# A change to a kernel

A Trainium2 kernel in raw Bass. Each change is traced through the code before it is run; then its result is given, and at the end why.

## The inputs

From the reference program:

~~~python
kernel_name = 'mk_audio_tower_d1_tok_audfeat512_r4_6028d5'
~~~

The reference program's inputs, by name, type and shape:

~~~text
x: float32 [8, 375, 128]
L0_tok_W: float32 [128, 640]
L0_tok_b: float32 [128]
L0_tok_gamma: float32 [128]
L0_tok_beta: float32 [128]
L0_attn_in_proj_w: float32 [512, 128]
L0_attn_x_proj_w: float32 [33, 256]
L0_attn_dt_w: float32 [256, 1]
L0_attn_dt_b: float32 [256]
L0_attn_conv_w: float32 [256, 1, 3]
L0_attn_conv_b: float32 [256]
L0_attn_A_log: float32 [256, 16]
L0_attn_D_param: float32 [256]
L0_attn_out_w: float32 [128, 256]
L0_attn_ln_g: float32 [256]
L0_attn_ln_b: float32 [256]
L0_ffn_w1: float32 [64, 128, 256]
L0_ffn_b1: float32 [64, 256]
L0_ffn_w2: float32 [64, 256, 128]
L0_ffn_b2: float32 [64, 128]
L0_ffn_router_w: float32 [128, 64]
L0_ffn_router_b: float32 [64]
~~~

## The kernel

This version passes the check below. Parts that the changes do not touch are left out, as marked.

~~~python
import math
from contextlib import ExitStack
import numpy as np
import concourse.bass as bass
from concourse import mybir
F32 = mybir.dt.float32
F16 = mybir.dt.float16
BF16 = mybir.dt.bfloat16
ALU = mybir.AluOpType
ACT = mybir.ActivationFunctionType
AX = mybir.AxisListType
P = 128
SEQS, FRAMES, DIM = 8, 375, 128
TAPS = 5
T = FRAMES - TAPS + 1
TOKENS = SEQS * T
INNER, HALVES = 256, 2
STATES = 16
EXPERTS, HIDDEN, TOPK = 64, 256, 42
EPS = 1e-5
BIAS = 32
# ... lines 22 to 26 left out
PASSES = 6
WIDE = -(-TOKENS // PASSES)
PAD = PASSES * WIDE - TOKENS
FULL_TILES = WIDE // P
PART = WIDE - FULL_TILES * P
# ... lines 32 to 35 left out
GROUP = 8
GROUPS = EXPERTS // GROUP
# ... lines 38 to 40 left out
EARLY = 2
TOWER_IN = 16 * 13
FIRST_IN = 16 * 5
XSCALE, WSCALE = 16.0, 16.0
CSCALE = 1024.0
# ... lines 46 to 53 left out
def done(turn):
    return turn + 1 + BIAS
def build(nc, x, tok_w, tok_b, gamma, beta, in_w, xproj_w, dt_w, dt_b, conv_w, conv_b, a_log, d_par,
          out_w, ln_g, ln_b, w1, b1, w2, b2, router_w, router_b, out):
    with ExitStack() as kept:
        def keep(name, shape, dt=F32):
            return kept.enter_context(nc.sbuf_tensor(name, shape, dt))
        hT = keep("hT", [P, TOKENS + PAD])
        ident = keep("ident", [P, P])
# ... lines 63 to 65 left out
        comb = keep("comb", [P, TOKENS + PAD], F16)
# ... lines 67 to 138 left out
def clear(nc, sems):
    nums = sorted(s.num for s in sems)
    first = nums[0]
    for at, num in enumerate(nums):
        if at + 1 == len(nums) or nums[at + 1] != num + 1:
            nc.gpsimd.sem_clear(range(first, num + 1))
            first = nums[min(at + 1, len(nums) - 1)]
    nc.all_engine_barrier()
def whole(nc, hT, ident, ones_ln, x_hi, x_lo, comb, consts, early, setup, dt_row, tower_in,
          loaded, first_in, w1, w2, out, begin):
    sems = []
    with ExitStack() as ctx:
# ... lines 151 to 155 left out
        def bank(name, shape=(P, 512)):
# ... lines 157 to 160 left out
        vec, rb, out_gT, out_bias, rw_neg, ones_row, ones_inner, eps, root_at, ln_scale, b2_hi, b2_lo, sel = (
# ... lines 162 to 203 left out
        yb, cen2, sq2 = (sb(n, [P, HALVES, T]) for n in ("yb", "cen2", "sq2"))
        yz, yn = yb, cen2
        rs2, cen3, sq3, rs3, xn3, lnv, step_2, r0_2, r0sq_2 = (
# ... lines 207 to 209 left out
        top, ssum, srec, wsum, wrec = (sb(n, [P, 3]) for n in ("top", "ssum", "srec", "wsum", "wrec"))
# ... lines 211 to 221 left out
        BUFS = 4
        W_GROUP = 4 * GROUP_COLS
        w_all = late("w_all", [P, GROUPS * W_GROUP], F16)
        m = [late(f"m{i}", [P, HALVES, WIDE]) for i in range(BUFS)]
        m_hi = [late(f"m_hi{i}", [P, HALVES, WIDE], F16) for i in range(BUFS)]
        m_lo = [late(f"m_lo{i}", [P, HALVES, WIDE], F16) for i in range(BUFS)]
        o_T = late("o_T", [P, WIDE])
        o_rows = late("o_rows", [P, FULL_TILES + 1, P])
        pair = [bank(f"pair{i}", (P, 2 * 512)) for i in range(2)]
        ysum = [bank(f"ysum{i}") for i in range(HALVES)]
# ... lines 232 to 240 stand in the diff
        z_bank, xp_bank, out_bank = post[:, HALVES * P:2 * HALVES * P], ysum[0], ysum[1]
        first_mean = [conv[0], conv[2]]
        first_x = [[conv[1], conv[3]], [ysum[0], ysum[1]]]
        first_z = [[conv[0], post], [post, pre]]
# ... lines 245 to 247 left out
        def sem(name):
            sems.append(ctx.enter_context(nc.semaphore(name)))
            return sems[-1]
        x_in = [sem(f"x_in{i}") for i in range(4)]
        w_in, vecs_in = sem("w_in"), sem("vecs_in")
        ident_ready, ones_ready = sem("ident_ready"), sem("ones_ready")
        flipped, flip_copied = sem("flipped"), sem("flip_copied")
        conv_ready, conv_out, stats_ready = sem("conv_ready"), sem("conv_out"), sem("stats_ready")
        bn_vector, bn_scalar = sem("bn_vector"), sem("bn_scalar")
        MOMENTS, VEPS, BN_PRODUCT, BN_STEP, BN_RSTD, BN_GAIN = range(1, 7)
        BN_LN, BN_R0, BN_R0SQ = range(1, 4)
        scaled, normed = sem("scaled"), sem("normed")
        xp_zeroed, pick_made, pick_ready = (sem(n) for n in ("xp_zeroed", "pick_made", "pick_ready"))
        tap_rows_ready, rw_ready = sem("tap_rows_ready"), sem("rw_ready")
        eps_ready, waited = sem("eps_ready"), sem("waited")
        zero_ready, a_capped_ready, a_exp_ready, a_neg_ready = (
            sem(n) for n in ("zero_ready", "a_capped_ready", "a_exp_ready", "a_neg_ready"))
        in_flipped, xp_flipped, out_flipped = sem("in_flipped"), sem("xp_flipped"), sem("out_flipped")
        in_copied, xp_copied, out_copied = sem("in_copied"), sem("xp_copied"), sem("out_copied")
        bias_summed, bias_ready = sem("bias_summed"), sem("bias_ready")
        pe_events = {n: sem(n) for n in (
# ... lines 269 to 271 left out
        act_events = {n: sem(n) for n in (
# ... lines 273 to 276 left out
        dve_events = {n: sem(n) for n in (
# ... lines 278 to 286 left out
        ev = {**pe_events, **act_events, **dve_events, **pool_events, **sp_events}
        def tokens(buf, b, at=0, n=T, parts=slice(0, P)):
# ... lines 289 to 297 left out
        def rsqrt_scalar(act, i, b, var):
# ... lines 299 to 302 left out
            if i == 3:
                act.activation(r0[i][:], lnv[:], ACT.Exp, scale=-0.5, bias=ln_scale[:]).then_inc(ev[f"r0_steps{i}"], 1)
            else:
                act.activation(r0[i][:], lnv[:], ACT.Exp, scale=-0.5).then_inc(ev[f"r0_steps{i}"], 1)
# ... lines 307 to 309 left out
        def rsqrt_vector(dve, i, b, var):
            dve.wait_ge(ev[f"r0_squared{i}"], done(b))
            dve.wait_ge(ev[f"rs{i}_ready"], done(b - 1))
            dve.scalar_tensor_tensor(out=step[i][:], in0=var, scalar=EPS, in1=r0sq[i][:],
                                     op0=ALU.add, op1=ALU.mult).then_inc(ev[f"vr_ready{i}"], 1)
        def newton_step(act, i, b):
            act.wait_ge(ev[f"vr_ready{i}"], done(b))
            act.activation(step[i][:], step[i][:], ACT.Identity, scale=-0.5, bias=root_at[:]).then_inc(ev[f"step_ready{i}"], 1)
        def make_root(eng, i, b, free, at):
            eng.wait_ge(ev[f"step_ready{i}"], done(b))
            eng.wait_ge(ev[free], at)
            eng.tensor_tensor(rs[i][:], step[i][:], r0[i][:], ALU.mult).then_inc(ev[f"rs{i}_ready"], 1)
        WHEN = {
# ... lines 323 to 326 left out
            "z_in1": 29, "raw3": 31, "silu": 31, "sum_up": 5, "gate": 4, "mean2": 6, "center2": 8, "sq2": 9,
            "var2": 8, "rsqrt2_scalar": 10, "rsqrt2_vector": 12, "newton2": 12, "root2": 11, "norm2": 12, "out_proj": 14, "residual": 17,
            "mean3": 15, "center3": 19, "sq3": 17, "var3": 19, "rsqrt3_scalar": 20, "rsqrt3_vector": 23, "newton3": 23, "root3": 24,
            "norm3": 24, "logits": 26, "x_high": 28, "x_low": 30, "top": 29, "exp": 26, "probs": 30, "exp_again": 29,
            "drop1": 31, "drop2": 32, "drop3": 33, "weights": 34, "cw_high": 33, "cw_low": 32, "comb_flip": 33, "comb_out": 34,
# ... lines 332 to 345 stand in the diff
            bank = in_bank(b)
            if hit(at, "mean1"):
                pe.wait_ge(normed, b + 1)
                if b == 2:
# ... lines 350 to 352 left out
                pe.matmul(bank[:, 0:T], ones_ln[:], tokens(hT, b), start=True, stop=True).then_inc(ev["mean1"], 1)
            if hit(at, "var1"):
                pe.wait_ge(ev["sq1_ready"], done(b))
                pe.matmul(bank[:, 0:T], ones_ln[:], sq1[:], start=True, stop=True).then_inc(ev["var1"], 1)
# ... lines 357 to 365 left out
            for h in range(HALVES):
                if hit(at, f"z_in{h}"):
                    pe.wait_ge(ev["raw_ready"], done(4 * b + 1 + h))
                    pe.matmul(bank[:, 0:T], z_T[:, h, :], xn1[:, 1:T + 1], start=True, stop=True).then_inc(ev["z_ready"], 1)
# ... lines 370 to 388 left out
        def in_scalar(act, b, at):
            bank = in_bank(b)
# ... lines 391 to 455 left out
        def in_vector(dve, b, at):
            bank = in_bank(b)
# ... lines 458 to 504 left out
            eng.tensor_tensor(yz[:], yb[:], zg[b % 3][:], ALU.mult).then_inc(ev["gated"], 1)
# ... lines 506 to 532 left out
        def sum_states(pe, b, s):
# ... lines 534 to 541 left out
            last.then_inc(ev["summed"], 1)
            if s == NS - 1:
                pe.wait_ge(ev["summed"], done(n))
# ... lines 545 to 556 left out
        def decays(act, b, s):
# ... lines 558 to 561 left out
            for h in range(HALVES):
                last = act.activation(dA[s % DEEP][:, h, 1:T], delta[q][:, h, 1:T], ACT.Exp, scale=a_neg[:, h, s:s + 1])
            last.then_inc(ev["dA_ready"], 1)
        def early_scalar(act, b, at):
            if hit(at, "early_high") and b < EARLY * SPLITS:
                if b == 0:
                    act.wait_ge(out_copied, 2)
                    act.wait_ge(bias_ready, 1)
# ... lines 570 to 577 stand in the diff
                grp, layer, i = b // SPLITS, b % SPLITS // 2, b % 2
                pool.wait_ge(early_scaled, b + 1)
                pool.tensor_tensor(split_part(1, grp, layer, i), staged(layer, i), split_part(0, grp, layer, i), ALU.subtract
                                   ).then_inc(early_lo, 1)
        def scan_scalar(act, b, s, beside):
            if s + AHEAD < NS:
                decays(act, b, s + AHEAD)
            elif b + 1 < SEQS:
# ... lines 586 to 593 left out
        def scan_vector(dve, b, s, beside):
# ... lines 595 to 600 left out
            dve.tensor_tensor(by_half, dx[q][:], by_half, ALU.mult).then_inc(ev["bx_ready"], 1)
# ... lines 602 to 610 left out
        def scan_gpsimd(pool, b, s, beside):
# ... lines 612 to 614 left out
            pool.wait_ge(ev[f"c_in{s % DEEP}"], 16 * (NS // DEEP * b + s // DEEP + 1) + BIAS)
            pool.wait_ge(ev["summed"], done(n - HC_DEEP))
# ... lines 617 to 619 left out
        def post_tensor(pe, b, at, when=WHEN):
            if hit(at, "mean2", when):
                pe.wait_ge(ev["gated"], done(b))
                if b == 0:
                    pe.wait_ge(ev["raw_ready"], done(4 * 2 + 3))
                pe.wait_ge(ev["comb_ready"], done(b - 1))
                for h in range(HALVES):
                    last = pe.matmul(post[:, 0:T], ones_inner[:], yz[:, h, :], start=(h == 0), stop=(h == 1))
                last.then_inc(ev["mean2"], 1)
            if hit(at, "var2", when):
                pe.wait_ge(ev["sq2_ready"], done(b))
                for h in range(HALVES):
                    last = pe.matmul(post[:, 0:T], ones_inner[:], sq2[:, h, :], start=(h == 0), stop=(h == 1))
                last.then_inc(ev["var2"], 1)
            if hit(at, "out_proj", when):
                pe.wait_ge(ev["yn_ready"], done(b))
                for h in range(HALVES):
                    last = pe.matmul(post[:, 0:T], out_gT[:, h, :], yn[:, h, :], start=(h == 0), stop=(h == 1))
                last.then_inc(ev["proj_ready"], 1)
            if hit(at, "mean3", when):
                pe.wait_ge(ev["h_ready"], done(b))
                pe.matmul(post[:, 0:T], ones_ln[:], tokens(hT, b), start=True, stop=True).then_inc(ev["mean3"], 1)
            if hit(at, "var3", when):
                pe.wait_ge(ev["sq3_ready"], done(b))
                pe.matmul(post[:, 0:T], ones_ln[:], sq3[:], start=True, stop=True).then_inc(ev["var3"], 1)
            if hit(at, "logits", when):
                pe.wait_ge(ev["xn3_ready"], done(b))
                for i, at in enumerate(ROUTE_AT):
                    pe.matmul(post[:, i * EXPERTS:(i + 1) * EXPERTS], xn3[:, at:at + P], rw_neg[:], start=True, stop=False)
                    last = pe.matmul(post[:, i * EXPERTS:(i + 1) * EXPERTS], ones_row[:], rb[:], start=False, stop=True)
                last.then_inc(ev["logits_ready"], 1)
            if hit(at, "comb_flip", when):
                pe.wait_ge(ev["cw_ready"], done(b))
                for i, at in enumerate(ROUTE_AT):
                    last = pe.transpose(post[:, at:at + P], cw[:, i, :, :].rearrange("p a e -> p (a e)"), ident[:])
                last.then_inc(ev["comb_flipped"], 1)
        def post_scalar(act, b, at, when=WHEN):
# ... lines 657 to 703 left out
        def post_vector(dve, b, at, when=WHEN):
# ... lines 705 to 752 left out
            if hit(at, "weights", when):
# ... lines 754 to 762 left out
                dve.scalar_tensor_tensor(out=cw[:, :, 0, :], in0=wm[:], scalar=CSCALE, in1=over_experts(wrec[:]),
                                         op0=ALU.mult, op1=ALU.mult).then_inc(ev["cw_big_ready"], 1)
        def post_gpsimd(pool, b, at, when=WHEN):
            if hit(at, "gate", when):
                make_gate(pool, b)
            if hit(at, "root2", when):
                make_root(pool, 2, b, "yn_ready", done(b - 1))
            if hit(at, "norm2", when):
                make_norm2(pool, b)
            if hit(at, "root3", when):
                make_root(pool, 3, b, "xn3_ready", done(b - 1))
            if hit(at, "norm3", when):
                make_norm3(pool, b)
            if hit(at, "x_low", when):
                pool.wait_ge(ev["xhi_ready"], done(b))
                pool.tensor_tensor(tokens(x_lo, b), xn3[:], tokens(x_hi, b), ALU.subtract).then_inc(ev["xlo_ready"], 1)
            if hit(at, "cw_low", when):
                pool.wait_ge(ev["cw_hi_ready"], done(b))
                pool.tensor_tensor(cw[:, :, 1, :], cw[:, :, 0, :], cw_hi[:], ALU.subtract).then_inc(ev["cw_ready"], 1)
        def steps(eng, in_stage, dt_stage, scan_stage, post_stage, b, early_stage=None):
            for s in range(NS):
                def beside(half):
# ... lines 785 to 797 left out
                    if b + 2 < SEQS:
                        in_stage(eng, b + 2, at)
                    if early_stage:
                        early_stage(eng, b, at)
                scan_stage(eng, b, s, beside)
# ... lines 803 to 810 stand in the diff
                eng.sem_inc(ev[name], BIAS + UNUSED.get(name, 0))
        def first_center(dve, b, cen):
            dve.wait_ge(ev["mean1"], done(b))
            dve.tensor_tensor(cen, tokens(hT, b), first_mean[b][:, 0:T], ALU.subtract).then_inc(ev["cen1_ready"], 1)
        def first_rsqrt_scalar(act, b, r0, r0sq):
# ... lines 816 to 818 left out
            act.activation(r0[:], lnv[:], ACT.Exp, scale=-0.5).then_inc(ev["r0_steps1"], 1)
            act.wait_ge(ev["r0_steps1"], done(2 * b + 1))
            act.activation(r0sq[:], r0[:], ACT.Square).then_inc(ev["r0_squared1"], 1)
        def first_norm(dve, b, cen, r0, r0sq, step, rs, xn):
            dve.wait_ge(ev["r0_squared1"], done(b))
            dve.scalar_tensor_tensor(out=step[:], in0=first_mean[b][:, 0:T], scalar=EPS, in1=r0sq[:],
                                     op0=ALU.add, op1=ALU.mult).then_inc(ev["vr_ready1"], 1)
            dve.wait_ge(ev["vr_ready1"], done(b))
            dve.scalar_tensor_tensor(out=rs[:], in0=step[:], scalar=-3.0, in1=r0[:],
                                     op0=ALU.add, op1=ALU.mult).then_inc(ev["rs1_ready"], 1)
            dve.wait_ge(ev["rs1_ready"], done(b))
            dve.scalar_tensor_tensor(out=xn[:, 1:T + 1], in0=cen, scalar=-0.5, in1=rs[:],
                                     op0=ALU.mult, op1=ALU.mult).then_inc(ev["xn1_ready"], 1)
# ... lines 832 to 841 left out
            last.then_inc(ev["xc_ready"], 1)
        def first_silu_z(act, b):
            for h in range(HALVES):
                act.wait_ge(ev["z_ready"], done(2 * b + h))
# ... lines 846 to 852 stand in the diff
        b2_hi_ready, b2_ready = sem("b2_hi_ready"), sem("b2_ready")
        up_ready = [sem(f"up{h}_ready") for h in range(HALVES)]
        cast_ready, gelu_done, m_ready = sem("cast_ready"), sem("gelu_done"), sem("m_ready")
        hi_ready, down_done = sem("hi_ready"), sem("down_done")
        lo_ready = {"dve": sem("dve_lo_ready"), "pool": sem("pool_lo_ready")}
        o_ready, o_flipped, rows_ready, stored = (
# ... lines 859 to 864 stand in the diff
        LAYERS = 2
        SPLITS = 2 * LAYERS
        def weight(part, layer, grp, j, h):
            return w_all[:, bass.ds(W_GROUP * grp + (2 * part + layer) * GROUP_COLS + (HALVES * j + h) * P, P)]
        def span(buf, b):
            return buf[:, bass.ds(b * WIDE, WIDE)]
        def wait_lo(eng, group, j):
            who = LO_ON[j % GROUP]
            per = LO_ON.count(who)
            eng.wait_ge(lo_ready[who], done(per * group + LO_ON[:j].count(who)))
        def wait_split(pe, grp, count):
            if grp < EARLY:
# ... lines 877 to 944 stand in the diff
                act.wait_ge(up_ready[h], done(n))
                act.activation(m[j % BUFS][:, h, :], up_bank[j % 2][h][:, 0:WIDE], ACT.Gelu, scale=1 / (XSCALE * WSCALE),
                               bias=b1_T[:, bass.ds(BLOCKS * grp + HALVES * j + h, 1)]).then_inc(gelu_done, 1)
        def high(act, n, j):
# ... lines 949 to 966 stand in the diff
                high(act, n, GROUP - 1)
        def staged(layer, i):
            return stage[i][:].rearrange("p (c k) -> p k c", k=BLOCKS) if layer == 0 else stage[i][:]
        def split_part(part, grp, layer, i):
            at = W_GROUP * grp + (2 * part + layer) * GROUP_COLS
# ... lines 972 to 1054 stand in the diff
        X_GROUPS, W_GROUPS = -(-ROW_TILES // 4), -(-TAPS // 4)
        LOAD_TILES = [(0, 4), (4, 12), (12, ROW_TILES - 1)]
        block = ctx.enter_context(nc.Block())
        @block.sync
        def _(sp):
            start(sp, sp_events)
            sp.dma_start(wrow[:], tok_w).then_inc(w_in, 16)
            for i, (a, z) in enumerate(LOAD_TILES):
# ... lines 1063 to 1067 left out
            for dst, src, into in later_loads:
                sp.dma_start(dst, src).then_inc(into, 16)
            def load(g, layer, i):
# ... lines 1071 to 1073 left out
                else:
                    sp.wait_ge(split_lo, at - 1 - EARLY * SPLITS)
                sp.dma_start(*weight_load(stage, w1, w2, g, layer, i)).then_inc(stage_in[i], 16)
            for b in range(SEQS):
# ... lines 1078 to 1080 left out
                sp.wait_ge(ev["c_stored"], 16 * (b + 1) + BIAS)
                for s in range(NS):
                    n = NS * b + s
                    sp.wait_ge(ev["hc_ready"], done(n - DEEP))
                    sp.dma_start(cs[s % DEEP][:], c_rows[q][s:s + 1, :].broadcast_to([P, T])).then_inc(ev[f"c_in{s % DEEP}"], 16)
# ... lines 1086 to 1088 left out
            sp.sem_inc(stored, BIAS)
# ... lines 1090 to 1092 left out
            def store(b, last_rows):
                sp.wait_ge(rows_ready, done(b))
                sp.dma_start(out_tokens[bass.ds(b * WIDE, FULL_TILES * P), :].rearrange("(n p) d -> p n d", p=P),
                             o_rows[:, 0:FULL_TILES, :]).then_inc(stored, 16)
# ... lines 1097 to 1103 left out
        def _(pool):
            start(pool, pool_events)
            pool.memset(ident[:], 0.0).then_inc(ident_ready, 1)
# ... lines 1107 to 1134 left out
            for i in range(2):
                pool.wait_ge(sel_made, i + 1)
                pool.affine_select(out=sel_raw[:], in_=sel_raw[:], compare_op=ALU.not_equal, fill=SELSCALE,
                                   base=-(EXPERTS - 1) - EXPERTS * i, pattern=[[1, EXPERTS]], channel_multiplier=1
                                   ).then_inc(sel_made, 1)
            pool.wait_ge(sel_made, 3)
            UNITS = P // GROUP
            for a, z in ((0, GROUP), (GROUP, EXPERTS)):
                pool.tensor_copy(sel[:, a * UNITS:z * UNITS].rearrange("p (e r) -> p e r", r=UNITS),
                                 sel_raw[:, a:z].unsqueeze(2).broadcast_to([P, z - a, UNITS])).then_inc(sel_ready, 1)
            for buf in (x_hi, x_lo, comb, hT):
# ... lines 1146 to 1152 stand in the diff
            start(pe, pe_events)
            for sm in (*up_ready, cast_ready, down_done, o_flipped):
                pe.sem_inc(sm, BIAS)
            pe.wait_ge(ident_ready, 2)
            pe.wait_ge(w_in, 16)
            for g in range(W_GROUPS):
                for k in range(4 * g, min(4 * g + 4, TAPS)):
                    last = pe.transpose(flip[g % 2][:, k % 4, :], wrow[:, k * DIM:(k + 1) * DIM], ident[:])
# ... lines 1161 to 1199 left out
            for b in range(2):
                pe.wait_ge(normed, b + 1)
                pe.matmul(first_mean[b][:, 0:T], ones_ln[:], tokens(hT, b), start=True, stop=True).then_inc(ev["mean1"], 1)
# ... lines 1203 to 1232 left out
                cast_states(pe, 0, st)
            run(pe, in_tensor, dt_tensor, scan_tensor, post_tensor)
            pe.wait_ge(sel_ready, 2)
            pe.wait_ge(b2_ready, 1)
            pe.wait_ge(padded, 4)
# ... lines 1238 to 1251 stand in the diff
        def _(act):
            start(act, act_events)
            for sm in (gelu_done, hi_ready, rows_ready):
                act.sem_inc(sm, BIAS)
            act.preload_act_table_set("natural_log_exp_and_others")
            for g in range(W_GROUPS):
                n = min(4, TAPS - 4 * g)
                act.wait_ge(flipped, g + 1)
                act.copy(wT[:, 4 * g:4 * g + n, :], flip[g % 2][:, 0:n, :]).then_inc(flip_copied, 1)
# ... lines 1261 to 1276 left out
            act.activation(bn_r0[:], bn_log[:], ACT.Exp, scale=-0.5).then_inc(bn_scalar, 1)
# ... lines 1278 to 1288 left out
            act.copy(z_T[:], z_bank.rearrange("p (n e) -> p n e", e=P)).then_inc(in_copied, 1)
# ... lines 1290 to 1297 left out
            act.wait_ge(first_in, FIRST_IN)
            act.copy(b2_hi[:], b2_in[:]).then_inc(b2_hi_ready, 1)
# ... lines 1300 to 1307 left out
            dt_scalar(act, 0, "dt_exp")
            dt_scalar(act, 0, "dt_rec")
            dt_scalar(act, 0, "dt_squares")
            act.wait_ge(a_neg_ready, 1)
# ... lines 1312 to 1327 stand in the diff
            for sm in (m_ready, lo_ready["dve"], o_ready):
                dve.sem_inc(sm, BIAS)
            dve.memset(xp_T[:], 0.0).then_inc(xp_zeroed, 1)
            for b in range(SEQS):
                if b == 5:
                    dve.wait_ge(tower_in, TOWER_IN)
                    for i in range(3):
                        for h in range(HALVES):
                            last = dve.tensor_scalar(tap_rows[:, i, h, :], in_rows[:, h, :], taps[:, h, i:i + 1], None, ALU.mult)
                    last.then_inc(tap_rows_ready, 1)
                    dve.tensor_scalar(a_capped[:], a_raw[:], A_LOG_CAP, None, ALU.min).then_inc(a_capped_ready, 1)
                    dve.tensor_scalar(rw_neg[:], rw[:], -1 / XSCALE, None, ALU.mult).then_inc(rw_ready, 1)
                dve.wait_ge(conv_out, b + 1)
                dve.bn_stats(stats[:, b, :], hT[:, b * T:(b + 1) * T]).then_inc(stats_ready, 1)
            dve.wait_ge(stats_ready, SEQS)
            dve.bn_aggr(mv[:], stats[:].rearrange("p b s -> p (b s)")).then_inc(bn_vector, 1)
            dve.wait_ge(bn_vector, MOMENTS)
            dve.tensor_scalar(veps[:], mv[:, 1:2], EPS, None, ALU.add).then_inc(bn_vector, 1)
            dve.wait_ge(bn_scalar, BN_R0SQ)
            dve.wait_ge(bn_vector, VEPS)
            dve.tensor_tensor(bn_step[:], bn_r0sq[:], veps[:], ALU.mult).then_inc(bn_vector, 1)
            dve.wait_ge(bn_vector, BN_PRODUCT)
            dve.tensor_scalar(bn_step[:], bn_step[:], -0.5, 1.5, ALU.mult, ALU.add).then_inc(bn_vector, 1)
            dve.wait_ge(bn_vector, BN_STEP)
            dve.tensor_tensor(rstd[:], bn_step[:], bn_r0[:], ALU.mult).then_inc(bn_vector, 1)
            dve.wait_ge(bn_vector, BN_RSTD)
            dve.wait_ge(vecs_in, 48)
            dve.tensor_tensor(gain[:], rstd[:], vecs[:, 1:2], ALU.mult).then_inc(bn_vector, 1)
            dve.wait_ge(bn_vector, BN_GAIN)
            def scale_bn(b):
                at = hT[:, b * T:(b + 1) * T]
                dve.tensor_scalar(at, at, mv[:, 0:1], gain[:, 0:1], ALU.subtract, ALU.mult).then_inc(scaled, 1)
# ... lines 1360 to 1382 left out
            dve.tensor_scalar(a_neg[:], a_exp[:], -1.0, None, ALU.mult).then_inc(a_neg_ready, 1)
# ... lines 1384 to 1387 left out
            dve.tensor_tensor(b2_lo[:], b2_in[:], b2_hi[:], ALU.subtract).then_inc(b2_ready, 1)
            dt_vector(dve, 0, "b_c_rest")
            dt_vector(dve, 0, "b_c_low")
            make_dt_s(dve, 0)
            make_series(dve, 0, 0)
# ... lines 1393 to 1407 stand in the diff
        "L0_ffn_router_w", "L0_ffn_router_b"]
_COLUMNS = ["L0_tok_b", "L0_tok_gamma", "L0_tok_beta", "L0_attn_dt_b", "L0_attn_conv_b", "L0_attn_D_param",
            "L0_attn_ln_g", "L0_attn_ln_b"]
def kernel(**inputs):
# ... lines 1412 to 1430 left out
~~~

## The check

Each version is built for the chip and then run in the instruction-level simulator with its race detector on. The run must end, and the outputs must be finite and agree with the reference within bounds. A version can fail by a data race, a semaphore race, a deadlock, NaN or inf, wrong values, a read of memory that it has not written, or a refusal by the build. The simulator fills memory that was never written with NaN and refuses most reads of bytes that still belong to an earlier tile. The race detector takes semaphore waits and drains, with what follows from them, as order. Queue order serves between TensorE's matmuls and transposes, except in the row-tile case below; on another engine it does not order a compute instruction's write after an earlier compute instruction's read, whatever the distance. It also counts as data races, when nothing orders them, two engines on one PSUM bank and 32-partition quadrant, reads included; two matmuls from different row tiles of one tiling mode into one bank and quadrant; and two Pool instructions in which different Q7 cores both read or both write the same 16 partitions, the cores being counted from each operand's start partition. A wait on an engine's compute instruction covers its earlier compute instructions. Most reads of SBUF or PSUM bytes last written under another tensor's name are refused, padding included.

## Change 1, to the kernel above

~~~diff
--- before.py
+++ after.py
@@ -232,9 +232,10 @@
         pre = bank("pre")
         post = bank("post")
         up_bank = [[pair[j][:, h * 512:(h + 1) * 512] for h in range(HALVES)] for j in range(2)]
-        cast = [pre, ysum[0]]
+        cast = [post, pre]
         y = ysum[1]
-        turned = post
+        turned = ysum[0]
+        opening_y = [ysum[1], ysum[0]]
         flip = [ysum[i][:].rearrange("p (a b) -> p a b", b=P) for i in range(2)]
         conv = [pair[i // 2][:, i % 2 * 512:(i % 2 + 1) * 512] for i in range(4)]
         tap_banks = [pre[:, 0:HALVES * P], pre[:, HALVES * P:2 * HALVES * P], post[:, 0:HALVES * P]]
@@ -332,14 +333,15 @@
             "early_high": 12, "early_low": 14,
         }
         TAIL = {
-            "sum_up": 0, "gate": 0, "mean2": 0, "center2": 2, "sq2": 3, "var2": 3, "rsqrt2_scalar": 5, "rsqrt2_vector": 5,
-            "newton2": 5, "root2": 5, "norm2": 5, "out_proj": 6, "residual": 7, "mean3": 7, "center3": 9, "sq3": 9,
-            "var3": 8, "rsqrt3_scalar": 10, "rsqrt3_vector": 10, "newton3": 12, "root3": 11, "norm3": 11, "logits": 12, "x_high": 14,
-            "x_low": 15, "top": 13, "exp": 14, "probs": 14, "exp_again": 15, "drop1": 15, "drop2": 16, "drop3": 16,
-            "weights": 16, "cw_high": 17, "cw_low": 15, "comb_flip": 15, "comb_out": 21,
+            "sum_up": 0, "gate": 0, "mean2": 3, "center2": 5, "sq2": 6, "var2": 6, "rsqrt2_scalar": 8, "rsqrt2_vector": 8,
+            "newton2": 8, "root2": 8, "norm2": 8, "out_proj": 9, "residual": 10, "mean3": 10, "center3": 12, "sq3": 12,
+            "var3": 11, "rsqrt3_scalar": 13, "rsqrt3_vector": 13, "newton3": 15, "root3": 14, "norm3": 14, "logits": 15, "x_high": 17,
+            "x_low": 18, "top": 16, "exp": 17, "probs": 17, "exp_again": 18, "drop1": 18, "drop2": 19, "drop3": 19,
+            "weights": 19, "cw_high": 20, "cw_low": 18, "comb_flip": 19, "comb_out": 24,
         }
+        LEFT = {"cw_high": 1, "comb_flip": 1, "comb_out": 3}
         def hit(at, name, when=WHEN):
-            return at == (name if isinstance(at, str) else when[name])
+            return at == (name if isinstance(at, str) else when.get(name))
         def in_bank(b):
             return post if b == 2 else pre
         def in_tensor(pe, b, at):
@@ -570,8 +572,8 @@
                     act.wait_ge(pick_ready, 1)
                     act.wait_ge(sel_ready, 2)
                     act.wait_ge(rw_ready, 1)
-                split_high(act, b // SPLITS, b % SPLITS // 2, b % 2)
-                act.wait_ge(split_hi[0], b + 1)
+                early_high(act, b // SPLITS, b % SPLITS // 2, b % 2)
+                act.wait_ge(early_hi, b + 1)
                 act.activation(stage[b % 2][:], stage[b % 2][:], ACT.Copy, scale=WSCALE).then_inc(early_scaled, 1)
         def early_gpsimd(pool, b, at):
             if hit(at, "early_low") and b < EARLY * SPLITS:
@@ -803,8 +805,12 @@
         def run(eng, in_stage, dt_stage, scan_stage, post_stage, early_stage=None):
             for b in range(SEQS):
                 steps(eng, in_stage, dt_stage, scan_stage, post_stage, b, early_stage)
+        def finish_routing(eng, post_stage):
             for at in range(2 * NS, 3 * NS):
                 post_stage(eng, SEQS - 2, at)
+        def chains(eng, post_stage, item):
+            post_stage(eng, SEQS - 2, item, LEFT)
+            post_stage(eng, SEQS - 1, item, TAIL)
         UNUSED = {"raw_ready": 2 * 2 * HALVES, "step_ready1": 2}
         def start(eng, events):
             for name in events:
@@ -846,7 +852,7 @@
                 last = act.activation(zg[b][:, h, :], first_z[b][h][:, 0:T], ACT.Silu)
             last.then_inc(ev["zg_ready"], 1)
         stage_in = [sem(f"stage{i}_in") for i in range(2)]
-        split_hi, split_lo = [sem(f"split{i}_hi") for i in range(2)], sem("split_lo")
+        early_hi, split_hi, split_lo = sem("early_hi"), sem("split_hi"), sem("split_lo")
         padded = sem("padded")
         early_scaled, early_lo = sem("early_scaled"), sem("early_lo")
         sel_made, sel_ready = sem("sel_made"), sem("sel_ready")
@@ -859,6 +865,8 @@
             sem("o_ready"), sem("o_flipped"), sem("rows_ready"), sem("stored"))
         UP_AHEAD = 3
         POST_GROUP = 5
+        OPENING = [(0, 0), (1, 0), (0, 1), (1, 1), *((grp, p) for grp in range(2, GROUPS) for p in range(2))]
+        ONE_CAST = 6
         LAST = NS * SEQS - 1
         LO_ON = ["dve", "pool", "pool", "pool"] * 2
         STORES = 2
@@ -877,68 +885,95 @@
                 pe.wait_ge(early_lo, SPLITS * grp + count)
             else:
                 pe.wait_ge(split_lo, SPLITS * (grp - EARLY) + count)
-        def spread(pe, b, grp, u):
-            n = EXPERTS * b + GROUP * grp
-            pe.wait_ge(m_ready, done(n - GROUP - 1))
-            pe.matmul(cast[u][:, 0:WIDE], sel[:, bass.ds(P * grp, P)], span(comb, b), start=True, stop=True).then_inc(cast_ready, 1)
-        def up(pe, b, grp, j):
-            n = EXPERTS * b + GROUP * grp + j
+        def cast_bank(k):
+            return pre if k < ONE_CAST else cast[k % 2]
+        def spread(pe, b, grp, k, bank):
+            if isinstance(k, int) and k < ONE_CAST:
+                pe.wait_ge(m_ready, done(GROUP * k - 1))
+            elif isinstance(k, int) and k == ONE_CAST:
+                pe.wait_ge(ev["comb_ready"], done(SEQS - 1))
+            else:
+                pe.wait_ge(m_ready, done(GROUP * k - GROUP - 1))
+            pe.matmul(bank[:, 0:WIDE], sel[:, bass.ds(P * grp, P)], span(comb, b), start=True, stop=True).then_inc(cast_ready, 1)
+        def up(pe, b, grp, j, n):
             for h in range(HALVES):
                 pe.wait_ge(gelu_done, done(2 * (n - 2) + h))
                 w_h, w_l = (weight(part, 0, grp, j, h) for part in range(2))
                 pe.matmul(up_bank[j % 2][h][:, 0:WIDE], w_h, span(x_hi, b), start=True, stop=False)
                 pe.matmul(up_bank[j % 2][h][:, 0:WIDE], w_h, span(x_lo, b), start=False, stop=False)
                 pe.matmul(up_bank[j % 2][h][:, 0:WIDE], w_l, span(x_hi, b), start=False, stop=True).then_inc(up_ready[h], 1)
-        def down(pe, b, grp, j, last):
-            n = EXPERTS * b + GROUP * grp + j
-            pe.wait_ge(hi_ready, done(n))
-            wait_lo(pe, GROUPS * b + grp, j)
+        def down(pe, k, grp, j, last, into):
+            pe.wait_ge(hi_ready, done(GROUP * k + j))
+            wait_lo(pe, k, j)
             for h in range(HALVES):
                 w_h, w_l = (weight(part, 1, grp, j, h) for part in range(2))
-                pe.matmul(y[:, 0:WIDE], w_h, m_hi[j % BUFS][:, h, :], start=False, stop=False)
-                pe.matmul(y[:, 0:WIDE], w_h, m_lo[j % BUFS][:, h, :], start=False, stop=False)
-                mm = pe.matmul(y[:, 0:WIDE], w_l, m_hi[j % BUFS][:, h, :], start=False, stop=last and h == HALVES - 1)
+                pe.matmul(into[:, 0:WIDE], w_h, m_hi[j % BUFS][:, h, :], start=False, stop=False)
+                pe.matmul(into[:, 0:WIDE], w_h, m_lo[j % BUFS][:, h, :], start=False, stop=False)
+                mm = pe.matmul(into[:, 0:WIDE], w_l, m_hi[j % BUFS][:, h, :], start=False, stop=last and h == HALVES - 1)
             mm.then_inc(down_done, 1)
-        def tensor_start(pe, b):
-            pe.wait_ge(o_ready, done(b - 1))
-            pe.matmul(y[:, 0:WIDE], b2_hi[:], span(comb, b), start=True, stop=False)
-            pe.matmul(y[:, 0:WIDE], b2_lo[:], span(comb, b), start=False, stop=False)
-        def turn_back(pe, b):
+        def tensor_start(pe, b, into):
+            pe.matmul(into[:, 0:WIDE], b2_hi[:], span(comb, b), start=True, stop=False)
+            pe.matmul(into[:, 0:WIDE], b2_lo[:], span(comb, b), start=False, stop=False)
+        def turn_back(pe, b, into=turned):
             pe.wait_ge(o_ready, done(b))
             pe.wait_ge(rows_ready, done(b - 1))
             for i, (a, z) in enumerate(OUT_TILES):
-                last = pe.transpose(turned[0:z, i * P:(i + 1) * P], o_T[:, a:a + z], ident[:])
+                last = pe.transpose(into[0:z, i * P:(i + 1) * P], o_T[:, a:a + z], ident[:])
             last.then_inc(o_flipped, 1)
-        def tensor_group(pe, b, grp, u, first, tail, end, between=None):
+        def tensor_opening(pe):
+            for k, (grp, p) in enumerate(OPENING):
+                for j in range(GROUP):
+                    to_k, to_j = (k, j + UP_AHEAD) if j + UP_AHEAD < GROUP else (k + 1, j + UP_AHEAD - GROUP)
+                    to_grp, to_p = OPENING[to_k] if to_k < len(OPENING) else (0, 2)
+                    if to_j == 0:
+                        if to_p == 0:
+                            wait_split(pe, to_grp, 2)
+                        if to_k == 2:
+                            pe.wait_ge(ev["xlo_ready"], done(SEQS - 2))
+                        if to_k == len(OPENING):
+                            pe.wait_ge(ev["xlo_ready"], done(SEQS - 1))
+                        if to_k >= ONE_CAST:
+                            spread(pe, to_p, to_grp, to_k, cast_bank(to_k))
+                    up(pe, to_p, to_grp, to_j, GROUP * to_k + to_j)
+                    if to_j == 1 and 0 < to_k < ONE_CAST:
+                        spread(pe, to_p, to_grp, to_k, cast_bank(to_k))
+                    if j == 0 and grp == 0:
+                        tensor_start(pe, p, opening_y[p])
+                    if p == 0 and j % (GROUP // 2) == 0:
+                        wait_split(pe, grp, 3 + j // (GROUP // 2))
+                    down(pe, k, grp, j, grp == GROUPS - 1 and j == GROUP - 1, opening_y[p])
+                    chains(pe, post_tensor, GROUP * k + j)
+                    if k == len(OPENING) - 1 and j == 2:
+                        turn_back(pe, 0, opening_y[0])
+        def tensor_group(pe, b, grp, u, tail, end, between=None):
+            k = GROUPS * b + grp
             for j in range(GROUP):
                 ahead = j + UP_AHEAD
                 if not (tail and end and ahead >= GROUP):
                     to_b, to_grp, to_j = b, grp, ahead
                     if ahead >= GROUP:
                         to_b, to_grp, to_j = (b + 1, 0, ahead - GROUP) if tail else (b, grp + 1, ahead - GROUP)
-                    if first and not (tail and ahead >= GROUP) and to_j == 0:
-                        wait_split(pe, to_grp, 2)
-                    if first and tail and to_j == 0:
-                        pe.wait_ge(ev["xlo_ready"], done(SEQS - 1))
-                        pe.wait_ge(ev["comb_ready"], done(SEQS - 1))
+                    to_k = GROUPS * to_b + to_grp
                     if to_j == 0:
-                        spread(pe, to_b, to_grp, 1 - u)
-                    up(pe, to_b, to_grp, to_j)
+                        if isinstance(k, int) and k == GROUPS * 2:
+                            pe.wait_ge(o_ready, done(1))
+                        spread(pe, to_b, to_grp, to_k, cast[1 - u])
+                    up(pe, to_b, to_grp, to_j, GROUP * to_k + to_j)
                 if j == 0 and isinstance(grp, int) and grp == 0:
-                    tensor_start(pe, b)
-                if first and j % (GROUP // 2) == 0:
-                    wait_split(pe, grp, 3 + j // (GROUP // 2))
-                down(pe, b, grp, j, tail and j == GROUP - 1)
-                if first:
-                    post_tensor(pe, SEQS - 1, GROUP * grp + j, TAIL)
+                    if isinstance(b, int) and b == 2:
+                        pe.wait_ge(rows_ready, done(0))
+                    else:
+                        pe.wait_ge(o_ready, done(b - 1))
+                    tensor_start(pe, b, y)
+                down(pe, k, grp, j, tail and j == GROUP - 1, y)
                 if between and u == 0 and j == 2:
                     between()
-        def gelu(act, b, grp, j):
-            n = EXPERTS * b + GROUP * grp + j
+        def gelu(act, k, grp, j):
+            n = GROUP * k + j
             if j >= BUFS:
-                wait_lo(act, GROUPS * b + grp, j - BUFS)
+                wait_lo(act, k, j - BUFS)
             else:
-                wait_lo(act, GROUPS * b + grp - 1, j - BUFS + GROUP)
+                wait_lo(act, k - 1, j - BUFS + GROUP)
             if isinstance(n, int) and n == 0:
                 act.wait_ge(ev["scan_done"], done(LAST))
             for h in range(HALVES):
@@ -949,18 +984,30 @@
             act.wait_ge(m_ready, done(n))
             act.wait_ge(down_done, done(n - BUFS))
             act.copy(m_hi[j % BUFS][:], m[j % BUFS][:]).then_inc(hi_ready, 1)
-        def scalar_group(act, b, grp, u, first, tail, end, between=None):
+        def copy_rows(act, b, source=turned):
+            act.wait_ge(o_flipped, done(b))
+            act.wait_ge(stored, 16 * STORES * b + BIAS)
+            act.copy(o_rows[:, 0:FULL_TILES, :], source[:, 0:FULL_TILES * P].rearrange("p (n d) -> p n d", d=P))
+            act.copy(o_rows[0:PART, FULL_TILES, :], source[0:PART, FULL_TILES * P:(FULL_TILES + 1) * P]
+                     ).then_inc(rows_ready, 1)
+        def scalar_opening(act):
+            for k, (grp, p) in enumerate(OPENING):
+                for j in range(GROUP):
+                    n = GROUP * k + j
+                    gelu(act, k, grp, j)
+                    if n > 0:
+                        if n == 1:
+                            act.wait_ge(ev["summed"], done(LAST))
+                        high(act, n - 1, (j - 1) % GROUP)
+                    chains(act, post_scalar, n)
+                    if k == len(OPENING) - 1 and j == 4:
+                        copy_rows(act, 0, opening_y[0])
+        def scalar_group(act, b, grp, u, tail, end, between=None):
+            k = GROUPS * b + grp
             for j in range(GROUP):
-                n = EXPERTS * b + GROUP * grp + j
-                gelu(act, b, grp, j)
-                if first and not tail and j in (2, 4) and grp + 1 >= EARLY:
-                    split_high(act, grp + 1, 0, j // 2 - 1)
-                if not (first and isinstance(grp, int) and grp == 0 and j == 0):
-                    if first and n == 1:
-                        act.wait_ge(ev["summed"], done(LAST))
-                    high(act, n - 1, (j - 1) % GROUP)
-                if first:
-                    post_scalar(act, SEQS - 1, GROUP * grp + j, TAIL)
+                n = GROUP * k + j
+                gelu(act, k, grp, j)
+                high(act, n - 1, (j - 1) % GROUP)
                 if between and u == 1 and j == 1:
                     between()
             if end and tail:
@@ -972,83 +1019,94 @@
             if layer == 0:
                 return w_all[:, at:at + GROUP_COLS].rearrange("p (k c) -> p k c", k=BLOCKS)[:, :, i * P // 2:(i + 1) * P // 2]
             return w_all[:, at + i * STAGE_COLS:at + (i + 1) * STAGE_COLS]
-        def split_high(eng, grp, layer, i):
+        def early_high(act, grp, layer, i):
             if grp == 0 and layer == 0:
-                eng.wait_ge(first_in, FIRST_IN)
+                act.wait_ge(first_in, FIRST_IN)
             else:
-                eng.wait_ge(stage_in[i], 16 * (LAYERS * grp + layer))
-            if grp >= EARLY:
-                eng.wait_ge(ev["summed"], done(LAST))
-                eng.wait_ge(ev["gated"], done(SEQS - 1))
+                act.wait_ge(stage_in[i], 16 * (LAYERS * grp + layer))
+            act.activation(split_part(0, grp, layer, i), staged(layer, i), ACT.Copy, scale=WSCALE).then_inc(early_hi, 1)
+        def parts_of(k):
+            if k < 4:
+                return [(EARLY, k // 2, k % 2)]
+            return [(k // 2 + 1, k % 2, i) for i in range(2)] if k // 2 + 1 < GROUPS else []
+        def split_high(dve, grp, layer, i):
+            dve.wait_ge(stage_in[i], 16 * (LAYERS * grp + layer))
+            dve.wait_ge(ev["summed"], done(LAST))
+            dve.wait_ge(ev["gated"], done(SEQS - 1))
             if grp >= POST_GROUP:
-                eng.wait_ge(ev["comb_ready"], done(SEQS - 1))
-            if grp < EARLY or layer == 0:
-                eng.activation(split_part(0, grp, layer, i), staged(layer, i), ACT.Copy, scale=WSCALE
-                               ).then_inc(split_hi[0], 1)
-            else:
-                eng.tensor_scalar(split_part(0, grp, 1, i), staged(1, i), WSCALE, None, ALU.mult
-                                  ).then_inc(split_hi[1], 1)
+                dve.wait_ge(ev["comb_ready"], done(SEQS - 1))
+            dve.tensor_scalar(split_part(0, grp, layer, i), staged(layer, i), WSCALE, None, ALU.mult).then_inc(split_hi, 1)
         def split_low(dve, grp, layer, i):
-            at = 2 * (grp - EARLY) + i + 1
-            dve.wait_ge(split_hi[layer], at + (EARLY * SPLITS if layer == 0 else 0))
+            dve.wait_ge(split_hi, SPLITS * (grp - EARLY) + LAYERS * layer + i + 1)
             dve.scalar_tensor_tensor(out=split_part(1, grp, layer, i), in0=staged(layer, i), scalar=WSCALE,
                                      in1=split_part(0, grp, layer, i), op0=ALU.mult, op1=ALU.subtract
                                      ).then_inc(split_lo, 1)
-        def weigh(dve, b, grp, u, j):
-            n = EXPERTS * b + GROUP * grp + j
+        def weigh(dve, k, j, bank):
+            n = GROUP * k + j
             dve.wait_ge(gelu_done, done(2 * n + 1))
             if isinstance(n, int) and n < BUFS:
                 dve.wait_ge(ev["summed"], done(LAST))
             if j == 0:
-                dve.wait_ge(cast_ready, done(GROUPS * b + grp))
+                dve.wait_ge(cast_ready, done(k))
             dve.tensor_tensor(m[j % BUFS][:], m[j % BUFS][:],
-                              cast[u][:, 0:WIDE].unsqueeze(1).broadcast_to([P, HALVES, WIDE]), ALU.mult).then_inc(m_ready, 1)
+                              bank[:, 0:WIDE].unsqueeze(1).broadcast_to([P, HALVES, WIDE]), ALU.mult).then_inc(m_ready, 1)
         def low(eng, n, j):
             eng.wait_ge(hi_ready, done(n))
             eng.wait_ge(down_done, done(n - BUFS))
             eng.tensor_tensor(m_lo[j % BUFS][:], m[j % BUFS][:], m_hi[j % BUFS][:], ALU.subtract).then_inc(lo_ready[LO_ON[j]], 1)
-        def vector_group(dve, b, grp, u, first, tail, end, between=None):
+        def add_up(dve, b, item, source=y):
+            dve.wait_ge(down_done, done(item))
+            dve.wait_ge(o_flipped, done(b - 1))
+            dve.scalar_tensor_tensor(out=o_T[:], in0=source[:, 0:WIDE], scalar=1 / CSCALE, in1=span(hT, b),
+                                     op0=ALU.mult, op1=ALU.add).then_inc(o_ready, 1)
+        def vector_opening(dve):
+            for k, (grp, p) in enumerate(OPENING):
+                parts = parts_of(k)
+                for j in range(GROUP):
+                    n = GROUP * k + j
+                    weigh(dve, k, j, cast_bank(k))
+                    if n > 0 and LO_ON[(j - 1) % GROUP] == "dve":
+                        low(dve, n - 1, (j - 1) % GROUP)
+                    for part, at in zip(parts, (2, 5)):
+                        if j == at:
+                            split_high(dve, *part)
+                        if j == at + 1:
+                            split_low(dve, *part)
+                    chains(dve, post_vector, n)
+                    if k == len(OPENING) - 1 and j == 1:
+                        add_up(dve, 0, GROUP * k - 1, opening_y[0])
+        def vector_group(dve, b, grp, u, tail, end, between=None):
+            k = GROUPS * b + grp
             for j in range(GROUP):
-                n = EXPERTS * b + GROUP * grp + j
-                weigh(dve, b, grp, u, j)
-                if LO_ON[(j - 1) % GROUP] == "dve" and not (first and isinstance(grp, int) and grp == 0 and j == 0):
+                n = GROUP * k + j
+                weigh(dve, k, j, cast[u])
+                if LO_ON[(j - 1) % GROUP] == "dve":
                     low(dve, n - 1, (j - 1) % GROUP)
-                if first and grp >= EARLY and j == 0:
-                    split_low(dve, grp, 1, 1)
-                if first and not tail and grp + 1 >= EARLY:
-                    if j in (2, 4):
-                        split_low(dve, grp + 1, 0, j // 2 - 1)
-                    if j in (5, 7):
-                        split_high(dve, grp + 1, 1, j // 2 - 2)
-                    if j == 6:
-                        split_low(dve, grp + 1, 1, 0)
-                if first:
-                    post_vector(dve, SEQS - 1, GROUP * grp + j, TAIL)
                 if between and u == 0 and j == 1:
                     between()
             if end and tail and LO_ON[GROUP - 1] == "dve":
                 low(dve, n, GROUP - 1)
-        def gpsimd_group(pool, b, grp, u, first, tail, end, between=None):
+        def gpsimd_opening(pool):
+            for k in range(len(OPENING)):
+                for j in range(GROUP):
+                    if LO_ON[j] == "pool":
+                        low(pool, GROUP * k + j, j)
+                    chains(pool, post_gpsimd, GROUP * k + j)
+        def gpsimd_group(pool, b, grp, u, tail, end, between=None):
             for j in range(GROUP):
                 if LO_ON[j] == "pool":
                     low(pool, EXPERTS * b + GROUP * grp + j, j)
-                if first:
-                    post_gpsimd(pool, SEQS - 1, GROUP * grp + j, TAIL)
-        def sequence(eng, group, b, first=False, end=False, between=None):
-            if first:
-                for grp in range(GROUPS):
-                    group(eng, b, grp, grp % 2, first, grp == GROUPS - 1, end, between)
-                return
+        def sequence(eng, group, b, end=False, between=None):
             for u in range(2):
-                group(eng, b, u, u, first, False, end, between)
+                group(eng, b, u, u, False, end, between)
             with eng.Fori(1, GROUPS // 2 - 1) as two_groups:
                 for u in range(2):
-                    group(eng, b, 2 * two_groups + u, u, first, False, end)
+                    group(eng, b, 2 * two_groups + u, u, False, end)
             for u in range(2):
-                group(eng, b, GROUPS - 2 + u, u, first, u == 1, end)
+                group(eng, b, GROUPS - 2 + u, u, u == 1, end)
         def passes(eng, group, between=None):
-            sequence(eng, group, 0, first=True)
-            with eng.Fori(1, PASSES - 1) as b:
+            sequence(eng, group, 2, between=between and (lambda: between(1)))
+            with eng.Fori(3, PASSES - 1) as b:
                 sequence(eng, group, b, between=between and (lambda: between(b - 1)))
             sequence(eng, group, PASSES - 1, end=True, between=between and (lambda: between(PASSES - 2)))
         x_rows = x.rearrange("b t d -> (b t) d")
@@ -1146,7 +1204,9 @@
                 pool.memset(buf[:, TOKENS:TOKENS + PAD], 0.0).then_inc(padded, 1)
             pool.sem_inc(lo_ready["pool"], BIAS)
             run(pool, in_gpsimd, dt_gpsimd, scan_gpsimd, post_gpsimd, early_gpsimd)
+            finish_routing(pool, post_gpsimd)
             pool.wait_ge(ev["summed"], done(LAST))
+            gpsimd_opening(pool)
             passes(pool, gpsimd_group)
         @block.tensor
         def _(pe):
@@ -1238,14 +1298,15 @@
             pe.wait_ge(ev["xlo_ready"], done((WIDE - 1) // T))
             pe.wait_ge(ev["comb_ready"], done((WIDE - 1) // T))
             pe.wait_ge(ev["dtabs_ready"], done(2 * SEQS - 1))
-            spread(pe, 0, 0, 0)
+            spread(pe, 0, 0, 0, cast_bank(0))
             wait_split(pe, 0, 2)
             for j in range(2):
                 pe.wait_ge(ev["scan_done"], done(LAST - 1 + j))
-                up(pe, 0, 0, j)
+                up(pe, 0, 0, j, j)
                 sum_states(pe, SEQS - 1, NS - LAG + j)
-            up(pe, 0, 0, 2)
+            up(pe, 0, 0, 2, 2)
             pe.wait_ge(ev["y_ready2"], done(SEQS - 1))
+            tensor_opening(pe)
             passes(pe, tensor_group, lambda b: turn_back(pe, b))
             turn_back(pe, PASSES - 1)
         @block.scalar
@@ -1312,16 +1373,11 @@
             act.wait_ge(zero_ready, 4 + DEEP)
             for st in range(AHEAD):
                 decays(act, 0, st)
-            def copy_rows(b):
-                act.wait_ge(o_flipped, done(b))
-                act.wait_ge(stored, 16 * STORES * b + BIAS)
-                act.copy(o_rows[:, 0:FULL_TILES, :], turned[:, 0:FULL_TILES * P].rearrange("p (n d) -> p n d", d=P))
-                act.copy(o_rows[0:PART, FULL_TILES, :], turned[0:PART, FULL_TILES * P:(FULL_TILES + 1) * P]
-                         ).then_inc(rows_ready, 1)
             run(act, in_scalar, dt_scalar, scan_scalar, post_scalar, early_scalar)
             act.preload_act_table_set("gelu_and_others")
-            passes(act, scalar_group, copy_rows)
-            copy_rows(PASSES - 1)
+            scalar_opening(act)
+            passes(act, scalar_group, lambda b: copy_rows(act, b))
+            copy_rows(act, PASSES - 1)
         @block.vector
         def _(dve):
             start(dve, dve_events)
@@ -1393,15 +1449,12 @@
             make_series(dve, 0, 1)
             make_delta(dve, 0)
             make_dx(dve, 0)
-            def add_up(b):
-                dve.wait_ge(down_done, done(EXPERTS * b + EXPERTS - 1))
-                dve.wait_ge(o_flipped, done(b - 1))
-                dve.scalar_tensor_tensor(out=o_T[:], in0=y[:, 0:WIDE], scalar=1 / CSCALE, in1=span(hT, b),
-                                         op0=ALU.mult, op1=ALU.add).then_inc(o_ready, 1)
             run(dve, in_vector, dt_vector, scan_vector, post_vector)
+            finish_routing(dve, post_vector)
             dve.wait_ge(padded, 4)
-            passes(dve, vector_group, add_up)
-            add_up(PASSES - 1)
+            vector_opening(dve)
+            passes(dve, vector_group, lambda b: add_up(dve, b, EXPERTS * b + EXPERTS - 1, opening_y[1] if isinstance(b, int) and b == 1 else y))
+            add_up(dve, PASSES - 1, EXPERTS * PASSES - 1)
 _INS = ["x", "L0_tok_W", "L0_tok_b", "L0_tok_gamma", "L0_tok_beta", "L0_attn_in_proj_w", "L0_attn_x_proj_w",
         "L0_attn_dt_w", "L0_attn_dt_b", "L0_attn_conv_w", "L0_attn_conv_b", "L0_attn_A_log", "L0_attn_D_param",
         "L0_attn_out_w", "L0_attn_ln_g", "L0_attn_ln_b", "L0_ffn_w1", "L0_ffn_b1", "L0_ffn_w2", "L0_ffn_b2",
~~~

### Trace

1. Hunks in order.
- Banks: `cast` becomes post/pre, `turned` becomes ysum[0], and `opening_y` is [ysum[1], ysum[0]].
- TAIL moves later, LEFT is added, and `hit` uses `.get`.
- Early splits use `early_hi`.
- `run` loses its routing tail to `finish_routing` (Pool, DVE). `chains` serves the rest.
- `split_hi` becomes one semaphore.
- OPENING has 16 entries and ONE_CAST is 6.
- Spread, up, down, weigh and gelu are indexed by k. Passes 0 and 1 are interleaved in four `*_opening` functions.
- Later splits all move to DVE.
- `passes` starts at pass 2, `copy_rows` and `add_up` take a source, and the call sites follow.

2. Numbering. T=371, TOKENS=2968, WIDE=495. OPENING covers k=0..15, n=0..127. `passes` starts at b=2, k=8*2+0=16, n=128. The Pool group's `EXPERTS * b + GROUP * grp + j` also gives 128. The last n is 383, matching `EXPERTS * PASSES - 1`. Ring slots use j%4, equal to n%4. `high(127)` is issued at n=128, before which come gelu(128) and up(128), the latter at PE k=15, j=5. There is no gap and no cycle.

3. Is any routing stage of sequence 6 lost or run twice? Offsets of 32 and above in WHEN are drop2, drop3, weights, cw_high, cw_low, comb_flip and comb_out. Printed code puts weights on DVE, cw_low on Pool and comb_flip on PE. LEFT names cw_high, comb_flip and comb_out. If cw_high or comb_out sat on DVE it would run twice; their bodies are left out. Weights closes `post_vector`, which fits both belonging to ScalarE. A key missing from LEFT gives None, which equals no item.

4. Does the start deadlock?
- DVE: the tail of 6, then weigh(0), which needs gelu(0) from PE's up(0).
- Act item 1: gelu(1), high(0) after m_ready(0), then cw_high(6) after DVE's weights.
- Pool: cw_low(6) waits for that, then `summed`, then gate(7).
- PE item 1: down(1) needs high(1) from Act item 2 and low(1) from Pool, both reachable, then comb_flip(6).
- Act item 3: comb_out(6). PE item 3: mean2 waits for comb_ready(6).
- DVE item 2: split_high waits for gated(7), from Pool's item 0, which needs only sum_up at DVE item 0 and earlier work.
It moves.

5. The single-cast stalls. At PE item 6, spread(1) waits for m_ready(7) before down(6) and var2. DVE reaches weigh(7) with gelu(7), up(7) (PE item 4) and lo(3); center2 at item 5 needs mean2 of PE item 3. Nothing there wants var2. At item 14, spread(2) wants m_ready(15): gelu(15) needs up(15) (PE item 12) and lo(11). DVE item 13 needs Act's rsqrt3 and so var3, PE item 11. Root3 on Pool item 14 waits for newton3 on Act item 15, which needs up(15) only. No cycle.

6. The late chain. Pool item 18, cw_low(7), waits for Act item 20; weights are DVE item 19. Act 20 needs gelu(20) with up(20) from PE item 17 and lo(16) from DVE, plus high(19) with down_done(15). PE item 19's down needs lo(19), after Pool's cw_low, but Act 20 does not need PE item 19. comb_flip then runs on PE 19 and comb_out on Act 24. The loop variable `at` is rebound inside logits to a ROUTE_AT value whose list is not printed; that rebinding is old and is unaffected by LEFT, which has no logits.

7. Cast banks. k=0..5 use pre, each spread after `m_ready` done(8k-1), so every weigh of the previous group has read it. k=6 goes to post after comb_ready(7), which follows the last ScalarE read of post. k=7 goes to pre after m_ready(47), the last weigh of k=5. k=15 is pre, and k=16 is post, matching `cast[u]` with u=0. DVE takes `cast_ready` done(k) each time, and spreads are issued in k order.

8. Accumulators. Pass 0 sits in ysum[1] and pass 1 in ysum[0], each with its own `start=True`. Different banks mean no has_written clash, as the Trainium skill's PSUM page ties the clear to one 2 KiB bank. `pe.wait_ge(ev["y_ready2"]...)` precedes both starts, and the old code reused both banks behind it. add_up(0) at DVE item 121 waits for down_done(119), the last item of k=14, which is (7,0). Correct.

9. Turning back. turn_back(0) overwrites ysum[1] after o_ready(0). copy_rows(0) reads it on Act at 124, and tensor_start(2) writes it after rows_ready(0). add_up(1) at k=16, j=1 reads ysum[0] after down_done(127), and writes o_T after o_flipped(0). turn_back(1) goes into ysum[0] after o_ready(1) and rows_ready(0). Later passes use o_ready(b-1). The lambda picks opening_y[1] only for integer 1. No collision is left.

10. Weights. parts_of gives group 2 over k=0..3, group 3 over k=4,5, and so on to group 7 over k=12,13. Group 2's up waits for split_lo 2, reached at k=1, before to_k=4. Group 3 waits for 6, reached at k=4, before to_k=6. split_low waits for 4(grp-2)+2·layer+i+1 in the exact order of increments. The down waits at 3 and 4 also match. SP's `split_lo` at-1-8 fits the same order, though `at` is not printed. stage_in for (2,0) is 64. Hi parts precede the lo increments on DVE, and each low waits for its high.

11. Is group 2's memory free at item 2, where it used to be written at item 10? Waits are summed(LAST) and gated(7). Late buffers overlay tower ones, at addresses left out. If cen2 or sq2 lay under group 2, the earlier write would race. Groups from POST_GROUP=5 wait for comb_ready(7), which suggests that chain buffers lie there. The placement cannot be seen; some risk stays.

12. Pass 1 operands. Columns 495..989 reach sequence 2. `to_k == 2` waits for xlo_ready(6), and comb_ready(6) was taken at PE item 3, before spread(2) at item 14. Pass 2 at to_k=16 waits for xlo_ready(7). gelu's bias still indexes by grp. Register-valued k fails the isinstance tests and takes the ordinary wait. The operands of the moved DVE `tensor_scalar` are SBUF, so legal.

13. Weighing. No certain fault appears. The riskiest new access is spread(6) into post, closed by `pe.wait_ge(ev["comb_ready"], done(SEQS - 1))`. Next is the earlier split of group 2, held only by `gated` and `summed`, with its overlay unseen. The forecast is a pass; the leftover would be a data race there.

Verdict before the run: it passes the check (chance of passing: 80 in 100).

### Result

The version passed the check.

## Why change 1 passed

A near version failed with a data race:

~~~text
PsumBankConflict: PSUM bank conflict (core 0): DVE READ(ysum1) and the earlier PE WRITE(ysum1) both use PSUM bank 5, partitions 0-31, and nothing orders them: the earlier instruction is PE instruction #2436 and engine DVE is only synchronized with PE instructions through #2422.
Prior Instruction I-5683 :  PE Matmult out=[dt.float32@ysum1_set:[[512, 128], [1, 495]]] in=[dt.float16@m_hi0_set+495:[[990, 128], [1, 495]], dt.float16@w_all_set+6272:[[65536, 128], [1, 128]]] start_tensor_calc=False stop_tensor_calc=False tile_size=(128, 128) tile_position=(0, 0)  update:S[down_done]++1
[cut]
~~~

From that version to this one:

~~~diff
--- before.py
+++ after.py
@@ -1454,5 +1454,5 @@
             dve.wait_ge(padded, 4)
             vector_opening(dve)
-            passes(dve, vector_group, lambda b: add_up(dve, b, EXPERTS * b + EXPERTS - 1))
+            passes(dve, vector_group, lambda b: add_up(dve, b, EXPERTS * b + EXPERTS - 1, opening_y[1] if isinstance(b, int) and b == 1 else y))
             add_up(dve, PASSES - 1, EXPERTS * PASSES - 1)
 _INS = ["x", "L0_tok_W", "L0_tok_b", "L0_tok_gamma", "L0_tok_beta", "L0_attn_in_proj_w", "L0_attn_x_proj_w",
~~~

Pass 1 accumulates in `opening_y[1]`, which is `ysum[0]`, while pass 2 accumulates in `y = ysum[1]`. For pass 2, `tensor_group` puts only `pe.wait_ge(rows_ready, done(0))` before `tensor_start`, so TensorE may fill `ysum[1]` before `add_up(1)` has run. The lambda's `opening_y[1] if isinstance(b, int) and b == 1 else y` sends that read to `ysum[0]`, after `down_done` 127.

The near version read `y` there. Its message names a DVE read of `ysum1` against a PE matmult reading `m_hi0` at offset 495 and `w_all` at 6272. With W_GROUP 8192 and GROUP_COLS 2048, 6272 is 3 × 2048 + 128: group 0, j=0, h=1, low part of the second layer. That is the last matmul of the down for n=128. DVE knew PE through #2422. Six up matmuls, two from `tensor_start` and six down matmuls make 14, which gives #2436.

The message supplies the deciding rule: nothing orders the two on bank 5. The PSUM page of the Trainium skill lists TensorE-write against VectorE-read on one bank and quadrant as a collision. On a chip the near version would also add the wrong bank's sum (not run).

The trace in hindsight. The forecast was right. Step 9 decided it: it gives `add_up(1)` the source `ysum[0]` and sees that the lambda selects it, though step 13 ranks `spread(6)` as the riskier access. Step 5 is false in "which needs up(15) only": in Act item 15, `gelu(15)` also waits for lo(11), and `high(14)` waits for m_ready(14) and down_done(10). All of these can be reached, so the conclusion stands. Step 3 guessed the engine of cw_high and comb_out from left-out bodies, and steps 4, 6 and 7 lean on that. Step 11 left the overlay of group 2 open, and the pass settles it for the simulator.

To carry over. When two accumulations are interleaved into separate PSUM banks and a later pass returns to one of them, check that each drain reads the bank its own pass wrote. Then check which wait holds the next pass's first matmul off that bank.
